# A change to a kernel

A Trainium2 kernel in raw Bass for eight cores. Each change is traced through the code before it is run; then its result is given, and at the end why.

## The inputs

From the reference program:

~~~python
kernel_name = 'mk_seq_postln_d2_jaxref_r8_e6acd0'
~~~

The reference program's inputs, by name, type and shape, before any split over the cores:

~~~text
L0_attn_x: float32 [16, 256, 256]
L0_attn_Wqkv: float32 [768, 256]
L0_attn_Wproj: float32 [256, 256]
L0_ffn_gate_w: float32 [704, 256]
L0_ffn_up_w: float32 [704, 256]
L0_ffn_down_w: float32 [256, 704]
L0_ffn_gate_s: float32 [704]
L0_ffn_up_s: float32 [704]
L0_ffn_down_s: float32 [256]
L1_attn_W_qkv: float32 [8192, 256]
L1_attn_W_z: float32 [4096, 256]
L1_attn_W_a: float32 [32, 256]
L1_attn_W_b: float32 [32, 256]
L1_attn_conv_w: float32 [8192, 1, 4]
L1_attn_A_log: float32 [32]
L1_attn_dt_bias: float32 [32]
L1_attn_norm_w: float32 [128]
L1_attn_W_out: float32 [256, 4096]
L1_ffn_gate_W_packed: int32 [2048, 128]
L1_ffn_gate_scales: float32 [2048, 8]
L1_ffn_up_W_packed: int32 [2048, 128]
L1_ffn_up_scales: float32 [2048, 8]
L1_ffn_down_W_packed: int32 [256, 1024]
L1_ffn_down_scales: float32 [256, 64]
~~~

## The kernel

This version passes the check below. Parts that the changes do not touch are left out, as marked.

~~~python
from contextlib import ExitStack
import concourse.bass as bass
from concourse import mybir
P = 128
F32 = mybir.dt.float32
F32R = mybir.dt.float32r
F16 = mybir.dt.float16
F8 = mybir.dt.float8e4
I32 = mybir.dt.int32
U8 = mybir.dt.uint8
SIGNS = 0x80808080 - (1 << 32)
ALU = mybir.AluOpType
# ... lines 13 to 16 left out
def idle_products(nc, to, weights, columns, n):
    for _ in range(n):
        nc.tensor.matmul(to, weights, columns, start=True, stop=True)
class Norm:
    def __init__(self, ctx, nc, name, tiles, groups=1, strided=False):
        def sb(what, shape):
            return ctx.enter_context(nc.sbuf_tensor(f"{name}_{what}", shape, F32))
        self.tiles, self.groups, self.strided = tiles, groups, strided
# ... lines 25 to 29 left out
        self.s_step, self.s_rstd, self.s_xn, self.s_turned, self.s_high, self.s_low = (ctx.enter_context(nc.semaphore(f"{name}_{n}")) for n in names)
    def tile(self, u, k):
        return k * self.groups + u if self.strided else u * self.tiles + k
    def part(self, columns, u):
        if self.strided:
            return columns.rearrange("p a (k g c) -> p (a k) g c", g=self.groups, c=P)[:, :, u, :]
        n = self.tiles * P
        return columns[:, :, u * n:u * n + n]
    def vector_stats(self, nc, dve, X, u):
        for k in range(self.tiles):
            last = nc.vector.bn_stats(self.stats[:, u, k, :], X[:, self.tile(u, k), :])
        last.then_inc(self.s_step, 1)
    def vector_var(self, nc, dve, u):
        dve.wait_ge(self.s_step, u * 3 + 1)
        for k in range(self.tiles):
            last = nc.vector.bn_aggr(self.mv[:, u, k, :], self.stats[:, u, k, :])
        last.then_inc(self.s_step, 1)
        dve.wait_ge(self.s_step, u * 3 + 2)
        nc.vector.tensor_scalar(self.var[:, u, :], self.mv[:, u, :, 1], LN_EPS, None, ALU.add).then_inc(self.s_step, 1)
    def gpsimd_rstd(self, nc, pool, mhalf, u):
        pool.wait_ge(self.s_step, u * 3 + 3)
        nc.gpsimd.tensor_tensor(self.rstd[:, u, :], self.var[:, u, :], mhalf[:, 0:self.tiles], ALU.pow).then_inc(self.s_rstd, 1)
    def vector_rows(self, nc, dve, X, u):
        dve.wait_ge(self.s_rstd, u + 1)
        for k in range(self.tiles):
            row = X[:, self.tile(u, k), :]
            nc.vector.tensor_scalar(row, row, self.mv[:, u, k, 0:1], self.rstd[:, u, k:k + 1], ALU.subtract, ALU.mult).then_inc(self.s_xn, 1)
    def tensor(self, nc, pe, X, pair, ident, u, odd_even):
        step = self.groups * P if self.strided else P
        for k in range(self.tiles):
            pe.wait_ge(self.s_xn, u * self.tiles + k + 1)
            for kk in range(2):
                cols = slice(kk, 256, 2) if odd_even else slice(kk * P, kk * P + P)
                last = nc.tensor.transpose(pair[:, kk, k * step:k * step + P], X[:, self.tile(u, k), cols], ident[:, :])
        last.then_inc(self.s_turned, 1)
    def scalar(self, nc, act, pair, XH, u, XT=None):
        act.wait_ge(self.s_turned, u + 1)
        if XT is not None:
            nc.scalar.activation(self.part(XT, u), self.turned(pair), ACT.Copy)
        nc.scalar.activation(self.part(XH, u), self.turned(pair), ACT.Copy).then_inc(self.s_high, 1)
    def vector_low(self, nc, dve, pair, XH, XL, u):
        dve.wait_ge(self.s_high, u + 1)
        nc.vector.tensor_tensor(self.part(XL, u), self.turned(pair), self.part(XH, u), ALU.subtract).then_inc(self.s_low, 1)
    def turned(self, pair):
        return self.part(pair, 0) if self.strided else pair
def softmax_attention(nc, c, X, XT, XH, XL, xT, w_qkv, w_proj, NB, constants, later, s_later, packed, values, to_scale):
# ... lines 76 to 78 left out
    with ExitStack() as ctx:
        def sb(name, shape, dt=F32):
            return ctx.enter_context(nc.sbuf_tensor("sa_" + name, shape, dt))
        bank = ctx.enter_context(nc.psum_tensor("sa_banks", [P, 8, 512], F32))
# ... lines 83 to 89 left out
        S = sb("scores", [P, 4, 384])
# ... lines 91 to 96 left out
        norm = Norm(ctx, nc, "sa_norm", 2, groups=2)
# ... lines 98 to 101 left out
        ctx.callback(nc.all_engine_barrier)
        ctx.callback(nc.clear_and_free_semaphores, list(s.values()))
# ... lines 104 to 146 left out
        def _(sp):
            sp.dma_start(w[:, :, 0:512], w_qkv[:, :, 0:512]).then_inc(s["qk_loaded"], 16)
            sp.dma_start(XT[:, :, 0:256], xT[:, :, 0:256]).then_inc(s["qk_loaded"], 16)
# ... lines 150 to 152 left out
            sp.dma_start(XT[:, :, 256:512], xT[:, :, 256:512]).then_inc(s["rest_loaded"], 16)
# ... lines 154 to 183 left out
        def _(pe):
            t = nc.tensor
            def project(b, k, name, at):
                for ct in range(2):
                    for kk in range(2):
                        o = k * 256 + ct * P
                        last = t.matmul(bank[:, at, ct * 256:ct * 256 + 256], w[:, kk, o:o + P], XT[:, kk, b * 256:b * 256 + 256], start=kk == 0, stop=kk == 1)
                last.then_inc(s[name], 1)
# ... lines 192 to 197 left out
            def score(n):
                b, ct, e, pair = heads(n)
                at = banks("score", n)
# ... lines 201 to 222 left out
            def turn(k):
                b, ct = divmod(k, 2)
                at = banks("turn", k)[0]
# ... lines 226 to 232 left out
            def cross(n):
                b, ct, e, pair = heads(n)
                at = banks("weigh", n)
# ... lines 236 to 270 left out
            def out_turn(b):
                at = banks("out_turn", b)[0]
# ... lines 273 to 279 left out
            def out_project(b):
                at = banks("out_project", b)[0]
# ... lines 282 to 287 left out
                last.then_inc(s["projected"], 1)
                if b:
                    pe.wait_ge(s["sums_kept"], UNITS // 2)
                    idle(2)
                    pe.wait_ge(norm.s_step, 3 * b + 1)
                    idle(2)
            def idle(n):
                idle_products(nc, bank[:, SUMS, 0:256], w[:, 0, 0:P], w[:, 1, 0:256], n)
            def turn_rows(b):
                pe.wait_ge(*before("turn_rows", b))
                norm.tensor(nc, pe, X, rows_turned(b), c["ident"], b, False)
# ... lines 299 to 308 left out
        def _(act):
            a = nc.scalar
            a.preload_act_table(ACT.Exp)
            def keep_q(b):
                act.wait_ge(s["q_done"], b + 1)
                for e in range(2):
                    a.activation(qz[:, b, :, e, :], bank[:, SUMS, :].rearrange("p (k t) -> p k t", k=2), ACT.Copy, scale=c["parity"][:, e:e + 1]).then_inc(s["q_kept"], 1)
# ... lines 316 to 320 left out
            def keep_v(b, at):
# ... lines 322 to 324 left out
                a.activation(V[:, b, :, :, 0:16], bank[:, at, :].rearrange("p (k h d) -> p k h d", k=2, d=16), ACT.Copy).then_inc(s["v_kept"], 1)
# ... lines 326 to 335 left out
            def weigh(j):
                if j < UNITS:
# ... lines 338 to 340 left out
                    at = banks("weigh", j)[0]
                    a.activation(ET[:, j % ETS, :, 0:384], bank[:, at:at + 2, 0:384], ACT.Exp, scale=-1.0).then_inc(s["exps"], 1)
                if j % 2 and 3 <= j <= UNITS + 1:
# ... lines 344 to 347 left out
                    a.activation(OT[:, g % 2, :], bank[:, SUMS, 0:256], ACT.Copy).then_inc(s["sums_kept"], 1)
            def out_turn(b):
                act.wait_ge(s["ao_turned"], b + 1)
                if b:
                    act.wait_ge(s["projected"], b)
                a.activation(aoT[:, :, :], bank[:, banks("out_turn", b)[0], :].rearrange("p (k t) -> p k t", k=2), ACT.Copy).then_inc(s["aoT"], 1)
# ... lines 354 to 361 left out
        def _(dve):
            v = nc.vector
            def score(n):
                b, ct, e, pair = heads(n)
                at = banks("score", n)
# ... lines 367 to 395 left out
            def out_project(b):
                if b == 0:
                    dve.wait_ge(s_later, 16 * len(later))
                dve.wait_ge(s["projected"], b + 1)
                rows = X[:, b * 2:b * 2 + 2, :]
                v.tensor_tensor(rows, bank[:, banks("out_project", b)[0], :].rearrange("p (t e) -> p t e", t=2), rows, ALU.add).then_inc(s["res"], 1)
                dve.wait_ge(s["res"], b + 1)
                norm.vector_stats(nc, dve, X, b)
                norm.vector_var(nc, dve, b)
            def turn_rows(b):
                norm.vector_rows(nc, dve, X, b)
            def low_rows(b):
                norm.vector_low(nc, dve, rows_turned(b), XH, XL, b)
# ... lines 409 to 412 left out
            v.memset(c["mhalf"][:, :], -0.5)
# ... lines 414 to 416 left out
            v.tensor_copy(c["ident16"][:, :], c["ident"][:, :])
# ... lines 418 to 424 left out
def gated_ffn(nc, name, c, X, XT, XH, XL, wgu, wd, scaled_by, sizes, func, gate_scale, up_scale, odd_even, out, s_stored, ahead=None, ready=None):
    IT = len(sizes)
    LAG, RING, HRING = 2, 4, 3
    whole_scale = 1.0 if scaled_by is None else Unpack.SCALE
    first_col = [sum(sizes[:i]) for i in range(IT)]
    with ExitStack() as ctx:
        def sb(what, shape, dt=F32):
            return ctx.enter_context(nc.sbuf_tensor(f"{name}_{what}", shape, dt))
        bank = ctx.enter_context(nc.psum_tensor(name + "_banks", [P, 8, 512], F32))
        gact = sb("gate_act", [P, 2, 512])
        h = sb("inter", [P, 2, 512])
# ... lines 436 to 446 stand in the diff
            guw, dnw = sb("gate_up_weights", [P, 2, 4, P]), sb("down_weights", [P, 2, 256])
        def stored(i):
            o, m = first_col[i], sizes[i]
            if scaled_by is None:
                return wgu[:, :, :, o:o + m].rearrange("p a k n -> p (a k) n"), wd[0:m, i, :]
            return wgu[:, :, :, o:o + m], wd[:, i % 2, i // 2 * 256:i // 2 * 256 + 256]
        def whole(i):
            return stored(i) if scaled_by is None else (guw[:, i % 2, :, :], dnw[:, i % 2, :])
        def high_low(i):
            if i < READY:
                return [x[:, i, :].rearrange("p (k n) -> p k n", k=4) for x in ready]
            return wH[:, i % RING, :, :], wL[:, i % RING, :, :]
        def rest_of_weights(engine, nc_engine, i):
# ... lines 460 to 464 left out
            if i >= READY:
                nc_engine.tensor_tensor(wL[:, i % RING, :, 0:m], gu, wH[:, i % RING, :, 0:m], ALU.subtract)
            nc_engine.tensor_tensor(dL[0:m, i % RING, :], dn, dH[0:m, i % RING, :], ALU.subtract).then_inc(s["w_low"], 1)
        @block.gpsimd
        def _(pool):
            g = nc.gpsimd
            for i in range(IT):
                if scaled_by is None:
# ... lines 473 to 482 left out
                    if i >= READY:
                        by = scales[:, 0:2, o:o + P].unsqueeze(2).to_broadcast([P, 2, 2, P])
                        g.tensor_tensor(guw[:, i % 2, :, :].rearrange("p (a k) n -> p a k n", a=2), gu, by, ALU.mult)
                    g.tensor_tensor(dnw[:, i % 2, :], dn, scales[:, 2, i // 2 * 256:i // 2 * 256 + 256], ALU.mult).then_inc(s["w_scaled"], 1)
            if ahead is not None:
# ... lines 488 to 495 stand in the diff
                for k in range(2):
                    sp.wait_ge(norm.s_xn, 2 * k + 2)
                    sp.dma_start(out[:, 2 * k:2 * k + 2, :], X[:, 2 * k:2 * k + 2, :]).then_inc(s_stored, 16)
                sp.wait_ge(s_stored, 32)
        @block.tensor
        def _(pe):
            t = nc.tensor
            def down(i):
# ... lines 504 to 506 left out
                    pe.wait_ge(s["w_low"], i + 1)
                for tt in range(4):
                    for k, (a, b) in enumerate(((hH, dH), (hH, dL), (hL, dH))):
                        last = t.matmul(bank[:, 4 + tt, 0:256], a[0:m, i % HRING, tt * P:tt * P + P], b[0:m, i % RING, :],
                                        start=i == 0 and k == 0, stop=i == IT - 1 and k == 2)
                    if i == IT - 1 and tt % 2:
# ... lines 513 to 520 stand in the diff
                    pe.wait_ge(s["w_high"], i + 1)
                for a, b, what, free in ((0, 0, "gated", "gate_kept"), (1, 2, "upped", "inter")):
                    if i >= 2:
                        pe.wait_ge(s[free], i - 1)
                        if m < P:
                            pe.sem_inc(s["passed"], 1)
                    n = 0
                    for w, x in ((whi, XH), (whi, XL), (wlo, XH)):
                        if w is wlo and i >= READY:
                            pe.wait_ge(s["w_low"], i + 1)
                        for kk in range(2):
                            last = t.matmul(bank[0:m, b + i % 2, :], w[:, 2 * a + kk, 0:m], x[:, kk, :], start=n == 0, stop=n == 5)
                            n += 1
                    last.then_inc(s[what], 1)
                if i >= LAG:
# ... lines 536 to 551 stand in the diff
            def split(i):
                m = sizes[i]
                gu, dn = whole(i)
                if scaled_by is not None:
                    act.wait_ge(s["w_scaled"], i + 1)
                if i >= RING:
                    act.wait_ge(s["down"], i - RING + 1)
                if i >= READY:
                    a.activation(wH[:, i % RING, :, 0:m], gu, ACT.Copy)
                a.activation(dH[0:m, i % RING, :], dn, ACT.Copy).then_inc(s["w_high"], 1)
            def high(i):
# ... lines 563 to 566 left out
                a.activation(hH[0:m, i % HRING, :], h[0:m, i % 2, :], ACT.Copy).then_inc(s["h_high"], 1)
            for i in range(2):
                split(i)
            for i, m in enumerate(sizes):
# ... lines 571 to 573 left out
                scale = whole_scale if gate_scale is None else gate_scale[0:m, i:i + 1]
                a.activation(gact[0:m, i % 2, :], bank[0:m, i % 2, :], func, scale=scale).then_inc(s["gate_kept"], 1)
                if i + 2 < IT:
                    split(i + 2)
                high(i)
                if ahead is not None and i == IT - 2:
# ... lines 580 to 588 stand in the diff
            def low(i):
                m = sizes[i]
                dve.wait_ge(s["h_high"], i + 1)
                if i >= HRING:
                    dve.wait_ge(s["down"], i - HRING + 1)
                v.tensor_tensor(hL[0:m, i % HRING, :], h[0:m, i % 2, :], hH[0:m, i % HRING, :], ALU.subtract).then_inc(s["h_low"], 1)
            if scaled_by is not None:
                for i in range(2):
                    rest_of_weights(dve, v, i)
            for i, m in enumerate(sizes):
# ... lines 599 to 603 left out
                if up_scale is None:
# ... lines 605 to 607 left out
                ins.then_inc(s["inter"], 1)
                if scaled_by is not None and i + 2 < IT:
                    rest_of_weights(dve, v, i + 2)
                low(i)
            for half in range(2):
# ... lines 613 to 626 stand in the diff
    def __init__(self, ctx, nc, packed, values):
        self.nc, self.packed, self.n = nc, packed, len(packed)
        self.words = ctx.enter_context(nc.sbuf_tensor("up_words", [P, self.n, 2048], I32))
        self.bytes = ctx.enter_context(nc.sbuf_tensor("up_bytes", [P, self.n, 512], I32))
        self.part = ctx.enter_context(nc.sbuf_tensor("up_parts", [P, 2, 512], I32))
        self.values = values
        names = ["loaded%d" % k for k in range(self.n)] + "joined parts made".split()
        self.s = {k: ctx.enter_context(nc.semaphore("s_up_" + k)) for k in names}
# ... lines 635 to 640 left out
    def vector(self, dve, i):
        v, s, (k, op) = self.nc.vector, self.s, divmod(i, self.OPS)
        four, a, b = self.bytes[:, k, :], self.part[:, 0, :], self.part[:, 1, :]
# ... lines 644 to 660 left out
K, Q, V0, V1 = range(4)
LEVELS = 7
TURNS = LEVELS - 1
class Decays:
    def __init__(self, ctx, nc, c, XT, w_ab, ab_rows, bank, spare, nbeta, NT, scratch):
        self.nc, self.c, self.XT, self.bank, self.nbeta, self.NT = nc, c, XT, bank, nbeta, NT
        self.tmp = spare[:, 0, 0:4 * NT * 32].rearrange("p (k t h) -> p k t h", k=4, t=NT)
        self.cols = spare[:, 1, 0:NT * 32]
        self.turned = ctx.enter_context(nc.sbuf_tensor("decay_rows", [P, P], F32))
        self.w, self.row = w_ab, ab_rows
        self.scratch, self.s_scratch = scratch
        self.s = {k: ctx.enter_context(nc.semaphore("s_ab_" + k)) for k in ("projected", "scalar", "vector", "cast", "turned", "kept")}
        self.ab = bank[:, 0, 0:NT * 64].rearrange("p (t n) -> p t n", n=64)
        self.first = bank[:, 1:3, :].rearrange("p b (j t) -> p (b j) t", j=2)
    def sync_store(self, sp):
        sp.wait_ge(self.s["kept"], 1)
        for tt in range(self.NT):
            sp.dma_start(self.scratch[tt // 2, :, tt % 2, :], self.turned[tt * 32:tt * 32 + 32, :]).then_inc(self.s_scratch, 16)
        sp.wait_ge(self.s_scratch, 16 * self.NT)
    def tensor_project(self, pe):
        for tile in range(self.NT):
            for kk in range(2):
                last = self.nc.tensor.matmul(self.bank[:, 0, tile * 64:tile * 64 + 64], self.XT[:, kk, tile * P:tile * P + P],
                                             self.w[:, kk, :], start=kk == 0, stop=kk == 1)
        last.then_inc(self.s["projected"], 1)
    def tensor_cast(self, pe):
        pe.wait_ge(self.s["scalar"], 6)
        for b in range(2):
            for j in range(2):
                for tt in range(2):
                    column = (2 * b + tt) * 32 + j
                    last = self.nc.tensor.transpose(self.first[:, 2 * b + j, tt * P:tt * P + P], self.cols[:, column:column + 1].to_broadcast([P, P]),
                                                    self.c["ident"][:, :])
        last.then_inc(self.s["cast"], 1)
    def tensor_turn(self, pe):
        self.nc.tensor.transpose(self.bank[:, 3, 0:P], self.cols, self.c["ident"][:, :]).then_inc(self.s["turned"], 1)
# ... lines 697 to 709 left out
    def scalar_decays(self, act):
        act.wait_ge(self.s["vector"], 3)
        self.nc.scalar.activation(self.cols.rearrange("p (t h) -> p t h", t=self.NT), self.tmp[:, 1, :, :], ACT.Exp, scale=-1.0).then_inc(self.s["scalar"], 1)
    def scalar_rows(self, act):
        act.wait_ge(self.s["turned"], 1)
        self.nc.scalar.activation(self.turned[:, :], self.bank[:, 3, 0:P], ACT.Copy).then_inc(self.s["kept"], 1)
    def vector_inputs(self, dve):
        dve.wait_ge(self.s["projected"], 1)
        self.nc.vector.tensor_tensor(self.tmp[:, 0, :, :], self.ab[:, :, 0:32], self.row[:, 0, :].unsqueeze(1).to_broadcast([P, self.NT, 32]),
                                     ALU.add).then_inc(self.s["vector"], 1)
    def vector_logs(self, dve):
# ... lines 721 to 724 left out
        v.tensor_tensor(tmp[:, 1, :, :], tmp[:, 0, :, :], self.row[:, 2, :].unsqueeze(1).to_broadcast([P, self.NT, 32]), ALU.mult).then_inc(s["vector"], 1)
# ... lines 726 to 731 left out
def linear_attention(nc, c, X, XT, XH, XL, scratch, w_in, w_out, taps, first_loads, MP2, moves, NH, NP, next_weights):
    N = NH
    NT = 4 * NP
    COPIES = 96
    with ExitStack() as ctx:
        def sb(name, shape, dt=F32):
            return ctx.enter_context(nc.sbuf_tensor(name, shape, dt))
        def sem(name):
            return ctx.enter_context(nc.semaphore(name))
        bank = ctx.enter_context(nc.psum_tensor("delta_banks", [P, 8, 512], F32))
        nbeta = sb("neg_beta_all", [P, NT, 32])
        w, wH, wL, cw, w_ab, ab_rows = first_loads
# ... lines 744 to 750 left out
        norm = sb("qk_norm", [P, 8])
# ... lines 752 to 770 left out
        oss = sb("o_sumsq", [P, 8])
        fq = sb("q_factor", [P, 2, 2, 2, 2])
        f2 = sb("q_factor2", [P, 2, 8])
        og = sb("o_gain_in", [P, 8])
        ogp = sb("o_gain_pow", [P, 8])
        gain = sb("o_gain", [P, 8])
# ... lines 777 to 793 stand in the diff
        def turned_banks(t):
            k = (PB[K], YB)[t]
            return of_half(bank[:, k:k + 2, :], 0)
        def of_half(x, t):
            return x.rearrange("p j (b t c) -> p (j b) t c", b=2, t=2)[:, :, t, :]
        def next_whole(i):
            return w[:, i, :].rearrange("p (a k n) -> p a k n", a=2, k=2)
        def keys_bank(m, b, part):
            return (YB, WB)[part] if m == 0 and b else PB[K + part]
        def sums_bank(which):
            return bank[:, PB[which], 0:4 * COPIES].rearrange("p (t n) -> p t n", t=4)
        narrow = [slice(k * 64, k * 64 + 64) for k in range(4)]
# ... lines 806 to 823 left out
        def identities(engine, lo, hi):
            blocks_of = Y16[:, lo:hi, :, :].rearrange("p l g (k t) -> p (l g k) t", k=4)
            return engine.tensor_copy(blocks_of, c["ident16"][:, :].unsqueeze(1).to_broadcast([P, (hi - lo) * 8, P]))
        @block.sync
        def _(sp):
            for i in range(NH + 3):
                if 0 < i < NH:
                    if i >= 2:
                        sp.wait_ge(s["kqv_low"], i - 1)
                    sp.dma_start(w[:, :, :], w_in[i][:, :, 0:512]).then_inc(s["kqv_loaded"], 16)
                    if i >= 2:
                        sp.wait_ge(s["conv_done"], (i - 1) * 4)
# ... lines 836 to 839 left out
                if 0 <= h < NH:
                    if h:
                        sp.wait_ge(s["z_low"], h)
                    sp.dma_start(wz[:, :, :], w_in[h][:, :, 512:768]).then_inc(s["z_loaded"], 16)
# ... lines 844 to 855 left out
                if 0 <= h:
                    if h:
                        sp.wait_ge(s["out_low"], h)
                    sp.dma_start(wo[:, :, :], w_out[h]).then_inc(s["out_loaded"], 16)
        @block.gpsimd
        def _(pool):
            g = nc.gpsimd
            def seeds(m):
                if m:
                    pool.wait_ge(s["scanned"], m * 4)
                else:
                    pool.wait_ge(decays.s["vector"], 5)
                g.tensor_copy(nbs[:, :, :].rearrange("p t (b j) -> p t b j", b=2),
                              nbeta[:, :, m * 2:m * 2 + 2].rearrange("p (b t) j -> p t b j", t=2)).then_inc(s["cols"], 1)
                pool.wait_ge(s["cols"], m + 1)
# ... lines 871 to 874 left out
            def kqv_low(m):
                pool.wait_ge(s["kqv_high"], m)
                g.tensor_tensor(wL[:, :, :], w[:, :, :], wH[:, :, :], ALU.subtract).then_inc(s["kqv_low"], 1)
            def z_low(m):
                pool.wait_ge(s["z_high"], m + 1)
                g.tensor_tensor(wzL[:, :, :], wz[:, :, :], wzH[:, :, :], ALU.subtract).then_inc(s["z_low"], 1)
            def square(m, which):
                pool.wait_ge(s["silu_done"], m * 4 + K + which + 1)
                if m:
                    pool.wait_ge(s["ss_done"], m * 2)
                elif which == 0:
                    pool.wait_ge(decays.s["scalar"], 6)
                else:
                    pool.wait_ge(decays.s["turned"], 1)
                g.tensor_tensor(sq[:, which, :], cv[:, K + which, :], cv[:, K + which, :], ALU.mult).then_inc(s["sq_done"], 1)
            def rnorm(m, which):
# ... lines 891 to 894 left out
                g.tensor_tensor(rr[:, o:o + 4], norm[:, o:o + 4], c["mhalf"][:, 0:4], ALU.pow).then_inc(s["rnorm"], 1)
            def wo_low(o):
                pool.wait_ge(s["out_high"], o + 1)
                g.tensor_tensor(woL[:, :, :], wo[:, :, :], woH[:, :, :], ALU.subtract).then_inc(s["out_low"], 1)
            def y_low(o):
                pool.wait_ge(s["y_high"], o + 1)
                g.tensor_tensor(yL[:, :, :], yT[:, :, :], yH[:, :, :], ALU.subtract).then_inc(s["y_low"], 1)
            def gain_pow(o):
                pool.wait_ge(s["gain_in"], o + 1)
                g.tensor_tensor(ogp[:, :], og[:, :], c["mhalf"][:, 0:8], ALU.pow).then_inc(s["gain_pow"], 1)
            def gain_pow_last(t):
                pool.wait_ge(s["gain_in"], N + t)
                cols = slice(4 * t, 4 * t + 4)
                g.tensor_tensor(ogp[:, cols], og[:, cols], c["mhalf"][:, 0:4], ALU.pow).then_inc(s["gain_pow"], 1)
            def next_scaled(i):
                codes, scales, s_scales, n_scales = next_weights
                if i == 0:
                    pool.wait_ge(s_scales, n_scales)
                    pool.wait_ge(s["proj"], N * 4)
                by = scales[:, 0:2, i * P:i * P + P].unsqueeze(2).to_broadcast([P, 2, 2, P])
                g.tensor_tensor(next_whole(i), codes[:, :, :, i * P:i * P + P], by, ALU.mult).then_inc(s["next_scaled"], 1)
# ... lines 916 to 926 left out
            def m16(m):
                pool.wait_ge(s["mp_done"], m * 4 + 3)
                if m:
                    pool.wait_ge(s["y_ready"], m * LEVELS)
                for k in range(2):
# ... lines 932 to 937 stand in the diff
                                ALU.is_ge, 0.0, base=0, channel_multiplier=1)
                identities(g, 3, 5)
                seeds(0)
                square(0, 0)
                square(0, 1)
                rnorm(0, 0)
                identities(g, 5, LEVELS).then_inc(s["filled"], 1)
                rnorm(0, 1)
                m16(0)
                kqv_low(1)
            def step(n):
# ... lines 949 to 956 left out
                later(kqv_low)
                output(wo_low)
                output(y_low)
                ahead(m16)
                now(z_low)
                ahead(rnorm, 1)
            def drain():
# ... lines 964 to 968 left out
                next_scaled(0)
                gain_pow_last(1)
                wo_low(last)
                next_scaled(1)
                for u in range(2):
                    after.gpsimd_rstd(nc, pool, c["mhalf"], u)
            steps(front, step, drain)
        @block.scalar
        def _(act):
            a = nc.scalar
            def scale_out(m, ct):
                act.wait_ge(s["proj"], m * 4 + ct + 1)
# ... lines 981 to 984 left out
                a.activation(cv[:, ct, :], bank[:, PB[ct], :], ACT.Copy, scale=cw[:, m % 2, ct, 3:4]).then_inc(s["conv_scaled"], 1)
            def kqv_high(m):
                act.wait_ge(s["kqv_loaded"], m * 16)
                act.wait_ge(s["proj"], m * 4)
                a.activation(wH[:, :, :], w[:, :, :], ACT.Copy).then_inc(s["kqv_high"], 1)
            def z_high(m):
                act.wait_ge(s["z_loaded"], (m + 1) * 16)
                if m:
                    act.wait_ge(s["z_done"], m * 2)
                a.activation(wzH[:, :, :], wz[:, :, :], ACT.Copy).then_inc(s["z_high"], 1)
            def wo_high(o):
                act.wait_ge(s["out_loaded"], (o + 1) * 16)
                if o:
                    act.wait_ge(s["out_done"], o * 2)
                a.activation(woH[:, :, :], wo[:, :, :], ACT.Copy).then_inc(s["out_high"], 1)
            def y_high(o):
# ... lines 1001 to 1003 left out
                a.activation(yH[:, :, :], yT[:, :, :], ACT.Copy).then_inc(s["y_high"], 1)
            def y_high_last(t):
                act.wait_ge(s["yT_kept"], (N - 1) * 2 + t + 1)
                act.wait_ge(s["out_done"], (N - 1) * 2)
                a.activation(of_half(yH, t), of_half(yT, t), ACT.Copy).then_inc(s["y_high"], 1)
            def next_high(i):
                act.wait_ge(s["next_scaled"], i + 1)
                a.activation(wH[:, i, :], w[:, i, :], ACT.Copy).then_inc(s["next_high"], 1)
            def silu(m, ct):
                act.wait_ge(s["conv_done"], m * 4 + ct + 1)
                a.activation(cv[:, ct, :], cv[:, ct, :], ACT.Silu).then_inc(s["silu_done"], 1)
            def norm_of(m, which):
                act.wait_ge(s["ss_done"], m * 2 + which + 1)
                a.activation(norm[:, 4 * which:4 * which + 4], sums_bank(which)[:, :, 0], ACT.Identity, bias=c["eps6"][:, 0:1]).then_inc(s["norm_done"], 1)
            def keep_v(m, half):
# ... lines 1019 to 1023 left out
                a.activation(VT2[:, m % 2, half, :], bank[:, 6 + half, :], ACT.Copy).then_inc(s["v_kept"], 1)
# ... lines 1025 to 1029 left out
            def keep_o(h, t):
                act.wait_ge(s["o_done"], h * 2 + t + 1)
                b = rows_bank(h, t)
                if h and t == 0:
                    if b == WB:
                        act.wait_ge(s["y_turned"], h * 2)
                    act.wait_ge(s["gain_in"], h)
                if b == WB:
                    a.activation(y[:, t, :], bank[:, b, :], ACT.Copy)
# ... lines 1039 to 1041 left out
            def keep_first(h, again):
                name = "w0b" if again else "w0a"
                act.wait_ge(s[name], h + 1)
                a.activation(W0[:, :], bank[:, WB, :], ACT.Copy).then_inc(s[name + "_kept"], 1)
            def round_v(h):
                act.wait_ge(s["v2_kept"], h + 1)
                a.activation(VR1[:, :], VT2[:, h % 2, 1, :], ACT.Copy).then_inc(s["v2_rounded"], 1)
            def keep_whole(n, lv):
# ... lines 1050 to 1052 left out
                for g in range(2):
                    ins = a.activation(TR[:, g, :], bank[:, XB[g], :], ACT.Copy)
                ins.then_inc(s["t_kept"], 1)
            def keep_x(n, lv):
                act.wait_ge(s["xt_ready"], n * TURNS + lv)
                if lv == 1:
                    a.activation(halves(flat(X16), 1, 1), halves(flat(Y16[:, 0, :, :]), 1, 1), ACT.Copy)
                a.activation(halves(flat(X16), lv, 0), packed(bank[:, XB[0], :], lv), ACT.Copy).then_inc(s["x_kept"], 1)
            def keep_t(n, lv):
                act.wait_ge(s["xt_ready"], n * TURNS + lv)
# ... lines 1063 to 1068 stand in the diff
                scale_out(0, Q)
                decays.scalar_decays(act)
                a.preload_act_table(ACT.Silu)
                silu(0, K)
                scale_out(0, V0)
                silu(0, Q)
                decays.scalar_rows(act)
# ... lines 1076 to 1078 left out
                kqv_high(1)
                silu(0, V0)
                silu(0, V1)
            def step(n):
                later, ahead, now, solving, output = heads_at(n)
                ahead(scale_out, K)
                solving(keep_first, 0)
                ahead(scale_out, Q)
# ... lines 1087 to 1090 left out
                ahead(silu, K)
                now(keep_t, 1)
                ahead(scale_out, V0)
                ahead(silu, Q)
                later(kqv_high)
# ... lines 1096 to 1141 left out
        def _(dve):
            v = nc.vector
            def conv(m, ct, lag):
                raw = bank[:, PB[ct], :].rearrange("p (s t) -> p s t", s=2)
                acc = cv[:, ct, :].rearrange("p (s t) -> p s t", s=2)
                if lag == 1:
                    dve.wait_ge(s["conv_scaled"], m * 4 + ct + 1)
                else:
                    dve.wait_ge(s["conv_step"], m * 8 + ct * 2 + lag - 1)
                v.scalar_tensor_tensor(acc[:, :, lag:256], raw[:, :, 0:256 - lag], cw[:, m % 2, ct, 3 - lag:4 - lag],
                                       acc[:, :, lag:256], ALU.mult, ALU.add).then_inc(s["conv_done" if lag == 3 else "conv_step"], 1)
            def scan(m, k):
                if k == 0:
                    if m:
                        dve.wait_ge(s["spread"], m * 16)
                    else:
                        dve.wait_ge(decays.s["cast"], 1)
# ... lines 1159 to 1162 left out
            def unit_k(m):
                dve.wait_ge(s["rk_cast"], m + 1)
                v.tensor_tensor(kn[:, :], bank[:, PB[K], :], cv[:, K, :], ALU.mult).then_inc(s["k_unit"], 1)
# ... lines 1166 to 1181 left out
            def gain_input_last(t):
                h, cols = N - 1, slice(4 * t, 4 * t + 4)
                dve.wait_ge(s["y_raw"], h * 2 + t + 1)
                v.tensor_tensor(og[:, cols], oss[:, cols], f2[:, h % 2, cols], ALU.mult).then_inc(s["gain_step"], 1)
                dve.wait_ge(s["gain_step"], N + t)
                v.tensor_scalar(og[:, cols], og[:, cols], 1.0 / 128, 1e-6, ALU.mult, ALU.add).then_inc(s["gain_in"], 1)
            def gain_of_last(t):
                cols = slice(4 * t, 4 * t + 4)
                dve.wait_ge(s["gain_pow"], N + t)
                v.tensor_tensor(gain[:, cols], ogp[:, cols], factors(N - 1)[:, cols], ALU.mult).then_inc(s["gain_done"], 1)
# ... lines 1192 to 1210 left out
            def gated_last(t):
# ... lines 1212 to 1214 left out
                dve.wait_ge(s["y_low"], h)
                v.scalar_tensor_tensor(of_half(yT, t), turned_banks(t), c["norm_w"][:, 0:1], of_half(zs[:, h % 2, :, :], t), ALU.mult, ALU.mult).then_inc(s["yT_kept"], 1)
            def y_low_last(t):
                dve.wait_ge(s["y_high"], N + t)
                v.tensor_tensor(of_half(yL, t), of_half(yT, t), of_half(yH, t), ALU.subtract).then_inc(s["y_low"], 1)
# ... lines 1220 to 1223 left out
            def next_low(i):
                dve.wait_ge(s["next_high"], i + 1)
                v.tensor_tensor(wL[:, i, :], w[:, i, :], wH[:, i, :], ALU.subtract)
            def y_low(o):
                dve.wait_ge(s["y_high"], o + 1)
                v.tensor_tensor(yL[:, :, :], yT[:, :, :], yH[:, :, :], ALU.subtract).then_inc(s["y_low"], 1)
            def gated(h, j):
                dve.wait_ge(s["zs_done"], h * 2 + 2)
                dve.wait_ge(s["y_turned"], h * 2 + j + 1)
                if h:
                    dve.wait_ge(s["y_low"], h)
                v.scalar_tensor_tensor(yT[:, j, :], bank[:, 6 + j, :], c["norm_w"][:, 0:1], zs[:, h % 2, j, :], ALU.mult, ALU.mult).then_inc(s["yT_kept"], 1)
            def add_out(h, b):
                dve.wait_ge(s["out_done"], h * 2 + b + 1)
                xs = X[:, 2 * b:2 * b + 2, :]
                v.tensor_tensor(xs, bank[:, 6 + b, :].rearrange("p (t e) -> p t e", t=2), xs, ALU.add).then_inc(s["added"], 1)
            def mask(n, lv):
# ... lines 1241 to 1243 left out
                v.tensor_tensor(Y16[:, lv, :, :].rearrange("p g (b two s) -> p g b two s", two=2, s=1 << lv)[:, :, :, 0, :],
                                bank[:, YB, :].rearrange("p (g b s) -> p g b s", g=2, s=1 << lv),
# ... lines 1246 to 1252 left out
            def residual(h, half):
# ... lines 1254 to 1256 left out
                v.tensor_tensor(RR[:, :], bank[:, WB, :], VT2[:, h % 2, half, :], ALU.add).then_inc(s["r2_kept" if half else "r1_kept"], 1)
            def solved(h, half):
                dve.wait_ge(s["c2" if half else "c1"], h + 1)
                v.tensor_tensor(W[:, half, :], bank[:, WB, :], W0[:, :], ALU.add).then_inc(s["w2_kept" if half else "w1_kept"], 1)
            def carried(h):
                dve.wait_ge(s["v2"], h + 1)
# ... lines 1263 to 1274 stand in the diff
                    conv(0, Q, lag)
                scan(0, 0)
                scan(0, 1)
                unit_k(0)
                scan(0, 2)
# ... lines 1280 to 1286 left out
            def step(n):
# ... lines 1288 to 1292 left out
                ahead(conv, K, 1)
                ahead(conv, K, 2)
                ahead(conv, K, 3)
                ahead(conv, Q, 1)
                solving(residual, 0)
                ahead(conv, Q, 2)
                output(gain_of)
                ahead(conv, Q, 3)
# ... lines 1301 to 1367 left out
        def _(pe):
            t = nc.tensor
            def project(m, ct):
                if ct == K and m:
                    pe.wait_ge(s["kqv_low"], m)
                if ct in (K, Q) and m:
                    pe.wait_ge(s["mp_done"], m * 4)
                elif m:
                    pe.wait_ge(s["v_kept"], m * 2 - (1 if ct == V0 else 0))
                for kk in range(2):
                    for k, (a, b) in enumerate(((wH, XH), (wH, XL), (wL, XH))):
                        ins = t.matmul(bank[:, PB[ct], :], a[:, kk, ct * P:ct * P + P], b[:, kk, :], start=kk == 0 and k == 0, stop=kk == 1 and k == 2)
                ins.then_inc(s["proj"], 1)
            def sums(m, which):
                pe.wait_ge(s["sq_done"], m * 2 + which + 1)
                pe.wait_ge(s["conv_done"], m * 4 + K + which + 1)
# ... lines 1384 to 1392 left out
            def turn_v(m, half):
                pe.wait_ge(s["silu_done"], m * 4 + V1 + 1)
# ... lines 1395 to 1400 left out
            def keys(m, b):
                if b == 0:
                    pe.wait_ge(s["k_unit"], m + 1)
                    pe.wait_ge(s["norm_done"], m * 2 + 2)
                    pe.wait_ge(s["silu_done"], m * 4 + Q + 1)
                elif m:
                    pe.wait_ge(s["mp_done"], m * 4 + 2)
                else:
                    pe.wait_ge(decays.s["kept"], 1)
# ... lines 1410 to 1430 left out
            def out_product(h, b, tiles=(0, 1)):
                if b == 0:
                    pe.wait_ge(s["out_low"], h + 1)
                    pe.wait_ge(s["y_low"], h + 1)
# ... lines 1435 to 1438 left out
            def out_product_last(tt):
                pe.wait_ge(s["out_low"], N)
                pe.wait_ge(s["y_low"], N + tt)
# ... lines 1442 to 1452 left out
            def gate(h, j):
                if j == 0:
                    pe.wait_ge(s["z_low"], h + 1)
                if h + 2 < N:
                    pe.wait_ge(s["conv_done"], (h + 2) * 4 + V0 + j + 1)
# ... lines 1458 to 1460 left out
                for kk in range(2):
                    for k, (a, b) in enumerate(((wzH, XH), (wzH, XL), (wzL, XH))):
                        ins = t.matmul(bank[:, 6 + j, :], a[:, kk, j * P:j * P + P], b[:, kk, :], start=kk == 0 and k == 0, stop=kk == 1 and k == 2)
                ins.then_inc(s["z_done"], 1)
            def level_left(n, lv):
# ... lines 1466 to 1471 left out
                for g in range(2):
                    for k in range(4):
                        xin = c["ident16"][:, :] if lv == 0 else Y16[:, 0, g, blocks[k]] if lv == 1 else X16[:, g, blocks[k]]
                        o = g * 256 + k * 64
                        last = t.matmul(packed(bank[:, YB, o:o + 64], lv), M16[:, g, blocks[k]], halves(xin, lv, 0), start=True, stop=True)
                last.then_inc(s["y_ready"], 1)
            def level_right(n, lv):
# ... lines 1479 to 1483 left out
                for g in range(2):
                    for k in range(4):
                        Y = Y16[:, lv, g, blocks[k]]
                        if lv == LEVELS - 1:
                            last = t.matmul(bank[:, XB[g], blocks[k]], Y, T16[:, g, blocks[k]], start=True, stop=True)
                        else:
                            o = g * 256 + k * 64
                            t.matmul(packed(bank[:, XB[0], o:o + 64], lv), T16[:, g, blocks[k]], halves(Y, lv, 0), start=True, stop=True)
                            last = t.matmul(packed(bank[:, XB[1], o:o + 64], lv), Y, halves(T16[:, g, blocks[k]], lv, 1), start=True, stop=True)
# ... lines 1493 to 1501 stand in the diff
                project(0, V0)
                project(0, V1)
                pe.wait_ge(decays.s["kept"], 1)
                idle(WB, 4)
                sums(0, 0)
                idle(WB, 3)
                sums(0, 1)
                idle(WB, 3)
                rk_cast(0)
                idle(WB, 2)
# ... lines 1512 to 1514 left out
                idle(XB[0], 4)
                pe.wait_ge(s["mp_done"], 3)
                idle(XB[0], 3)
            def products(h, lhs, rhs, done, to=WB):
# ... lines 1519 to 1523 left out
            def matrix(h, part, at):
                return lambda k: MP2[:, h % 3, k, part, at * P:at * P + P]
            def first(h, half):
                if half == 0:
# ... lines 1528 to 1531 left out
                    products(h, inverse(0), VR2[:, h % 2, :], "w0a")
                else:
                    pe.wait_ge(s["v2_rounded"], h + 1)
                    products(h, inverse(1), VR1, "w0b")
# ... lines 1536 to 1545 left out
            def rows_out(h, half):
                to = rows_bank(h, half)
                if half == 0:
                    pe.wait_ge(s["w2_kept" if to == WB else "w1_kept"], h + 1)
# ... lines 1550 to 1631 left out
                    after.tensor(nc, pe, X, after_banks[u], c["ident"], u, True)
                    idle(YB, 5, TR)
            steps(front, step, drain)
def program(nc, a, out, NB=16, NH=16):
    NT = 2 * NB
    with ExitStack() as ctx:
        def sb(name, shape, dt=F32):
            return ctx.enter_context(nc.sbuf_tensor(name, shape, dt))
        X = sb("X", [P, NT, 256])
        XT = sb("XT", [P, 2, NT * P])
        XH, XL = sb("XT_high", [P, 2, NT * P], F32R), sb("XT_low", [P, 2, NT * P], F32R)
# ... lines 1643 to 1646 left out
        s_out = ctx.enter_context(nc.semaphore("s_out"))
        scratch = (nc.dram_tensor("decay_scratch", (NT // 2, 32, 2, P), F32, kind="Internal").ap(), ctx.enter_context(nc.semaphore("s_scratch")))
        s_later = ctx.enter_context(nc.semaphore("s_later"))
# ... lines 1650 to 1655 left out
        with ExitStack() as own:
            def sw(name, shape):
                return own.enter_context(nc.sbuf_tensor(name, shape, F32))
# ... lines 1659 to 1684 left out
def _layout(i):
# ... lines 1686 to 1697 left out
    def cols(s):
# ... lines 1699 to 1722 left out
    after = np.where(r[None] > r[:, None], np.float32(1e30), np.float32(0))
# ... lines 1724 to 1740 left out
~~~

## The check

Each version is built for the chip and then run in the instruction-level simulator with its race detector on. The run must end, and the outputs must be finite and agree with the reference within bounds. A version can fail by a data race, a semaphore race, a deadlock, NaN or inf, wrong values, a read of memory that it has not written, or a refusal by the build. The simulator fills memory that was never written with NaN and refuses most reads of bytes that still belong to an earlier tile.

## Change 1, to the kernel above

~~~diff
--- before.py
+++ after.py
@@ -436,11 +436,10 @@
         hH, hL = sb("inter_high", [P, HRING, 512], F32R), sb("inter_low", [P, HRING, 512], F32R)
         wH, wL = sb("gate_up_high", [P, RING, 4, P], F32R), sb("gate_up_low", [P, RING, 4, P], F32R)
         dH, dL = sb("down_high", [P, RING, 256], F32R), sb("down_low", [P, RING, 256], F32R)
-        norm = Norm(ctx, nc, name + "_norm", 2, groups=2)
+        norm = None if out is None else Norm(ctx, nc, name + "_norm", 2, groups=2)
         names = "w_scaled w_high w_low gated upped gate_kept inter h_high h_low down down_half res passed ahead_high".split()
         s = {k: ctx.enter_context(nc.semaphore(f"{name}_s_{k}")) for k in names}
         block = ctx.enter_context(nc.Block())
-        tail_banks = [bank[:, 2 * u:2 * u + 2, 0:256] for u in range(2)]
         READY = 0 if ready is None else 2
         if scaled_by is not None:
             scales, s_scales, n_scales = scaled_by
@@ -488,8 +487,9 @@
                 whole_w, high_w, low_w = ahead
                 pool.wait_ge(s["ahead_high"], 1)
                 g.tensor_tensor(low_w, whole_w, high_w, ALU.subtract)
-            for u in range(2):
-                norm.gpsimd_rstd(nc, pool, c["mhalf"], u)
+            if norm is not None:
+                for u in range(2):
+                    norm.gpsimd_rstd(nc, pool, c["mhalf"], u)
         @block.sync
         def _(sp):
             if out is not None:
@@ -513,8 +513,6 @@
                         last.then_inc(s["down_half"], 1)
                 if i < IT - 1:
                     last.then_inc(s["down"], 1)
-            def idle(at, n):
-                idle_products(nc, bank[:, at, :], wH[:, 0, 0, :], wH[:, 1, :, :], n)
             for i, m in enumerate(sizes):
                 whi, wlo = high_low(i)
                 if i >= READY:
@@ -536,16 +534,6 @@
                     down(i - LAG)
             for i in range(IT - LAG, IT):
                 down(i)
-            if out is None:
-                idle(2, 6)
-                pe.wait_ge(norm.s_step, 1)
-                idle(2, 4)
-                pe.wait_ge(norm.s_step, 4)
-                idle(2, 4)
-                norm.tensor(nc, pe, X, tail_banks[0], c["ident"], 0, odd_even)
-                idle(2, 2)
-                norm.tensor(nc, pe, X, tail_banks[1], c["ident"], 1, odd_even)
-                idle(4, 9)
         @block.scalar
         def _(act):
             a = nc.scalar
@@ -580,9 +568,6 @@
                     a.activation(ahead[1], ahead[0], ACT.Copy).then_inc(s["ahead_high"], 1)
             if ahead is not None:
                 a.preload_act_table_set("natural_log_exp_and_others")
-            if out is None:
-                for u in range(2):
-                    norm.scalar(nc, act, tail_banks[u], XH, u, XT)
         @block.vector
         def _(dve):
             v = nc.vector
@@ -613,14 +598,13 @@
                 dve.wait_ge(s["down_half"], half + 1)
                 src, rows = bank[:, 4 + 2 * half:6 + 2 * half, 0:256], X[:, 2 * half:2 * half + 2, :]
                 v.scalar_tensor_tensor(rows, src, whole_scale, rows, ALU.mult, ALU.add).then_inc(s["res"], 1)
-                dve.wait_ge(s["res"], half + 1)
-                norm.vector_stats(nc, dve, X, half)
-                norm.vector_var(nc, dve, half)
-            for half in range(2):
-                norm.vector_rows(nc, dve, X, half)
-            if out is None:
+                if norm is not None:
+                    dve.wait_ge(s["res"], half + 1)
+                    norm.vector_stats(nc, dve, X, half)
+                    norm.vector_var(nc, dve, half)
+            if norm is not None:
                 for half in range(2):
-                    norm.vector_low(nc, dve, tail_banks[half], XH, XL, half)
+                    norm.vector_rows(nc, dve, X, half)
 class Unpack:
     SCALE = 64.0
     OPS = 5
@@ -777,17 +761,19 @@
         y = sb("y_rows", [P, 2, 512])
         yT = XT
         yH, yL = sb("y_cols_high", [P, 2, 512], F32R), sb("y_cols_low", [P, 2, 512], F32R)
+        YB, XB, WB, PB = 0, (1, 2), 3, (4, 5, 6, 7)
         decays = Decays(ctx, nc, c, XT, w_ab, ab_rows, bank, sq, nbeta, NT, scratch)
+        front_norm = Norm(ctx, nc, "in_norm", 2, groups=2)
+        front_banks = [bank[:, PB[Q + u], :].rearrange("p (a n) -> p a n", a=2) for u in range(2)]
         after = Norm(ctx, nc, "out_norm", 2, groups=2, strided=True)
         after_banks = [bank[:, 2:4, :], bank[:, 4:6, :]]
-        names = ("next_scaled next_high kqv_loaded taps_loaded0 taps_loaded1 z_loaded out_loaded out_high out_low y_high y_low kqv_high kqv_low z_high z_low cols proj conv_scaled conv_step conv_done silu_done "
+        names = ("XT_kept next_scaled next_high kqv_loaded taps_loaded0 taps_loaded1 z_loaded out_loaded out_high out_low y_high y_low kqv_high kqv_low z_high z_low cols proj conv_scaled conv_step conv_done silu_done "
                  "pair spread scanned sq_done ss_done norm_done rnorm rk_cast k_unit filled v_turned v_kept kk_done mp_done m16_done "
                  "seeded minus_i z_done zs_done y_ready y_masked t_first xt_ready x_kept t_kept w0a w0a_kept r1 r1_kept c1 "
                  "w1_kept v2 v2_kept v2_rounded w0b w0b_kept r2 r2_kept c2 w2_kept o_done y_raw o_sq y_scaled gain_step gain_in gain_pow "
                  "gain_done y_turned yT_kept out_done added q_step q_fac").split()
         s = {k: sem("s_" + k) for k in names}
         block = ctx.enter_context(nc.Block())
-        YB, XB, WB, PB = 0, (1, 2), 3, (4, 5, 6, 7)
         blocks = [slice(k * P, k * P + P) for k in range(4)]
         def rows_bank(h, half):
             return XB[half] if h == N - 1 else WB
@@ -932,6 +918,8 @@
                     g.affine_select(M16[:, k, :].rearrange("p (k t) -> p k t", k=4), MP2[:, m % 3, :, 0, k * 256:k * 256 + P], [[0, 4], [1, P]],
                                     ALU.not_equal, 1.0, base=0, channel_multiplier=-1).then_inc(s["m16_done"], 1)
             def front():
+                for u in range(2):
+                    front_norm.gpsimd_rstd(nc, pool, c["mhalf"], u)
                 g.memset(pair[:, :], 1.0).then_inc(s["pair"], 1)
                 pool.wait_ge(s["pair"], 1)
                 g.affine_select(pair[:, :].rearrange("p (b two) -> p b two", two=2), pair[:, :].rearrange("p (b two) -> p b two", two=2), [[-2, 64], [0, 2]],
@@ -1063,6 +1051,10 @@
                 a.activation(halves(flat(T16), lv, 1), packed(bank[:, XB[1], :], lv), ACT.Copy).then_inc(s["t_kept"], 1)
             def front():
                 decays.scalar_row(act)
+                for u in range(2):
+                    front_norm.scalar(nc, act, front_banks[u], XH, u)
+                for u in range(2):
+                    a.activation(front_norm.part(XT, u), front_banks[u], ACT.Copy).then_inc(s["XT_kept"], 1)
                 scale_out(0, K)
                 decays.scalar_exp(act)
                 decays.scalar_log(act)
@@ -1263,12 +1255,20 @@
                 rows = VT2[:, h % 2, 1, :]
                 v.tensor_tensor(rows, bank[:, WB, :], rows, ALU.add).then_inc(s["v2_kept"], 1)
             def front():
+                for u in range(2):
+                    front_norm.vector_stats(nc, dve, X, u)
+                    front_norm.vector_var(nc, dve, u)
+                for u in range(2):
+                    front_norm.vector_rows(nc, dve, X, u)
                 v.memset(seed[:, :, P:2 * P], 0.0)
-                identities(v, 0, 3)
+                for u in range(2):
+                    front_norm.vector_low(nc, dve, front_banks[u], XH, XL, u)
+                identities(v, 0, 2)
                 conv(0, K, 1)
                 conv(0, K, 2)
                 decays.vector_inputs(dve)
                 conv(0, K, 3)
+                identities(v, 2, 3)
                 decays.vector_logs(dve)
                 decays.vector_beta(dve)
                 for lag in (1, 2, 3):
@@ -1493,9 +1493,29 @@
                 last.then_inc(s["xt_ready"], 1)
             def idle(at, n, columns=XH):
                 idle_products(nc, bank[:, at, :], columns[:, 0, 0:P], columns[:, 0, :], n)
+            def project_half(u, rest):
+                pe.wait_ge(front_norm.s_low if rest else front_norm.s_high, u + 1)
+                cols = slice(u * 256, u * 256 + 256)
+                products = [(a, b, kk) for a, b in ((wH, XL),) for kk in range(2)] if rest else [(a, b, kk) for a, b in ((wH, XH), (wL, XH)) for kk in range(2)]
+                for i, (a, b, kk) in enumerate(products):
+                    last = t.matmul(bank[:, PB[K], cols], a[:, kk, 0:P], b[:, kk, cols], start=not rest and i == 0, stop=rest and i == 1)
+                if rest and u:
+                    last.then_inc(s["proj"], 1)
             def front():
-                project(0, K)
+                idle(WB, 6, wH)
+                for u in range(2):
+                    pe.wait_ge(front_norm.s_step, u * 3 + 1)
+                    idle(WB, 4, wH)
+                for u in range(2):
+                    front_norm.tensor(nc, pe, X, front_banks[u], c["ident"], u, False)
+                    idle(WB, 2, wH)
+                for u in range(2):
+                    project_half(u, False)
+                    if u == 0:
+                        project_half(u, True)
+                pe.wait_ge(s["XT_kept"], 2)
                 decays.tensor_project(pe)
+                project_half(1, True)
                 project(0, Q)
                 decays.tensor_cast(pe)
                 decays.tensor_turn(pe)
~~~

### Trace

1. Hunks in order.
 - `gated_ffn` builds `norm` only when `out` is given. `tail_banks`, its `idle`, the PE tail, the ACT tail and the DVE `vector_low` tail go, and Pool and DVE norm work is guarded by `norm is not None`.
 - `linear_attention` sets `YB, XB, WB, PB` earlier and adds `front_norm`, `front_banks` and semaphore `XT_kept`.
 - Pool `front` gains two `gpsimd_rstd`. ACT `front` gains two XH copies and two XT copies.
 - DVE `front` gains stats, var, rows and low, and moves identity level 2 behind `conv(0, K, 3)`.
 - PE `front` gains idles on `wH`, the transposes, and `project_half` in place of `project(0, K)`.

2. Removed block. The waits that leave are `s_step`, `s_xn`, `s_turned`, `s_high` and `dve.wait_ge(s["res"], half + 1)`, all serving the removed norm when `out is None`. The last X write there is the `scalar_tensor_tensor` that increments `res`. Does anything in the new front read X too early? The `with nc.Block()` of the FFN ends before the next function starts. The passing code already carried X, XT and XH across that point with no semaphore, for instance `project(0, K)` with `m == 0`. Remaining uses of `norm` are under `out is not None` or the new guards.

3. Bank names. `PB[Q + u]` with `Q = 1` gives banks 5 and 6. The rearrangement `"p (a n) -> p a n", a=2` gives [P, 2, 256]. In `tensor`, with `strided` False, `step` is 128, so `kk, k` in 0..1 fill all of [2, 256]. `tile(u, k) = 2u + k` covers X rows 0 to 3. `part(XH, u)` is `[:, :, u*256:u*256+256]`, the same shape. `PB` is defined before use.

4. The statistics chain. For u = 0, `s_step` goes 1, 2, 3; for u = 1 it goes 4, 5, 6. All increments come from DVE in queue order. Pool waits for 3 and 6, PE idles wait for 1 and 4. `vector_rows` waits `s_rstd` 1 and 2, which follow `var`, which follows `mv`. X is rewritten in place only after its `bn_stats` counted. `c["mhalf"]` is set in the softmax block. These waits cover each read.

5. PE transposes. Four `s_xn` increments; the waits are 1, 2 for u = 0 and 3, 4 for u = 1. The fp32 transposes write fp32 to banks 5 and 6, which nothing has used yet in this block. The idles write bank 3, and their operands are `wH[:, 0, 0:P]` and `wH[:, 0, :]`. Are those bytes written? `project(0, K)` read the same `wH` without a wait in the passing kernel, and the FFN's `ahead` pair writes a high and a low half in the earlier block.

6. Split K projection. u = 0: `wH·XH` for two kk, `wL·XH` for two kk, with start on the first; then `wH·XL` twice, stop on i == 1. That is six products in bank 4, columns 0:256. u = 1 then issues start=True in the same bank. Does that destroy the first half? The Trainium skill's PSUM page says `first_mm` clears bits over the bank and leaves data. The first half is finished by then, so its sum stays. The `wH·XL` products of u = 1 follow with start=False onto bits set by their own columns. `tensor_project` between them goes to bank 0. `proj` rises once, as before, after both halves.

7. XT. The only early reader is `decays.tensor_project`, now behind `pe.wait_ge(s["XT_kept"], 2)`; two ACT copies increment it once each. `yT = XT` is written much later, behind chains that follow `proj`.

8. Reuse of banks 5 and 6. `project(0, Q)` has no wait at m = 0 and writes bank 5. Before it PE has waited for `XT_kept` 2 (ACT reads of both banks done) and, in `project_half(1, True)`, for `s_low` 2 (DVE reads done, hence also XH and XL complete). `project(0, V0)` on bank 6 is behind the same waits.

9. ACT against DVE on one bank. ACT runs XH0 (bank 5), XH1 (bank 6), XT0 (bank 5), XT1 (bank 6). DVE low0 on bank 5 needs only `s_high` 1, and low1 on bank 6 needs only `s_high` 2. Nothing orders low0 with XT0, nor low1 with XT1. The old `scalar` did XT before the XH increment, so the pair was ordered. A 512-element fp32 subtract takes about 0.7 µs on DVE, and XH1 about 0.6 µs on ACT, so overlap is possible. Both accesses are reads and cannot change any value. The skill's PSUM page says reads against reads in one bank and quadrant do raise a collision on silicon, so this is a real chip hazard. Whether the simulator's detector counts two reads as a conflict is not shown. This stays open as the main risk.

10. Deadlock. PE: s_step (DVE), s_xn (DVE after Pool), s_high (ACT), s_low (DVE), XT_kept (ACT). ACT waits `s_turned`, then `proj` in `scale_out(0, K)` only after both XT copies. DVE reaches `conv(0, K, 1)`, which needs `scale_out`, only after both low steps. Pool's new waits need only DVE's first instructions. The chain has no cycle in the printed lines. The body of `scalar_row` is left out; it was already first on ACT.

11. Identity level 2 moves later on DVE but still lies inside `front`, ahead of the masks DVE itself issues on `Y16`. PE reads of masked levels come after those.

12. Transpose order. `odd_even` in the FFN is no longer used, and the front passes False. The value that `program` gave is in left-out lines, so agreement with the layout of `w_in` cannot be settled here; nothing printed contradicts it.

13. Build. New buffers total a few hundred bytes per partition, and seven semaphores are added here. All Pool operands are SBUF; the PSUM reads are on ACT and DVE, with one PSUM operand each.

14. Weighing. No value, ordering of a write, or wait count fails in the printed lines. The riskiest reuse is `project(0, Q)` on bank 5, closed by `pe.wait_ge(s["XT_kept"], 2)` together with the `s_low` wait. The unordered ACT and DVE reads of banks 5 and 6 could be reported as a bank conflict, with the layout argument a smaller second risk. The forecast is a pass, with a data race as the main alternative.

Verdict before the run: it passes the check (chance of passing: 64 in 100).

### Result

The version failed with a data race.

~~~text
PsumBankConflict: PSUM bank conflict (core 0): Activation READ(delta_banks) and the earlier DVE READ(delta_banks) both use PSUM bank 5, partitions 0-31, and nothing orders them: the earlier instruction is DVE instruction #219 and engine Activation is only synchronized with DVE instructions through #217.
Prior Instruction I-3679 : DVE TensorTensor wait:S[in_norm_high_kept]>=1 out=[dt.float32r@XT_low_set:[[1024, 128], [512, 2], [1, 256]]] in=[dt.float32@delta_banks_set+2560:[[4096, 128], [1, 512]], dt.float32r@XT_high_set:[[1024, 128], [512, 2], [1, 256]]] op=AluOpType.subtract  update:S[in_norm_low_kept]++1
Current Instruction I-2119 : ACT Activation out=[dt.float32@XT_set:[[1024, 128], [512, 2], [1, 256]]] in=[dt.float32@delta_banks_set+2560:[[4096, 128], [1, 512]], 0, 1, 0] func=ActivationFunctionType.Copy  update:S[s_XT_kept]++1
~~~

## Trying a fix

Step 9 already found this fault: DVE #219 is `low0`, counted by `in_norm_low_kept`, and the Activation is `XT0`, both on bank 5. ACT's view through #217 stops short of it. Bank 6 has the same gap; a wait for `s_low` before each XT copy closes both.

~~~diff
--- before.py
+++ after.py
@@ -1055,4 +1055,5 @@
                     front_norm.scalar(nc, act, front_banks[u], XH, u)
                 for u in range(2):
+                    act.wait_ge(front_norm.s_low, u + 1)
                     a.activation(front_norm.part(XT, u), front_banks[u], ACT.Copy).then_inc(s["XT_kept"], 1)
                 scale_out(0, K)
~~~

Each XT copy now follows the DVE subtract on its own bank, 5 or 6. The subtracts need only `s_high` 1 and 2, which ACT raises before its first new wait, so no cycle forms. PE's wait for `XT_kept` 2 stays reachable, and no buffer or semaphore is added. The remaining risk is a fault that the first one hid, such as the transpose order fixed by `False` or a conflict in left-out lines. A pass is likely. Chance of passing: 85 in 100.

The patched version passed the check.

The pass confirms that a wait for `s_low` orders both read pairs and that no second fault was hidden, in the simulator; the patched version was not run on a chip. It cures the fault. `XT_kept` 2 now also follows the second subtract, so `decays.tensor_project` can no longer overlap that subtract. For half 0, passing `XT` to `front_norm.scalar` would order the pair without a new wait.

## Why change 1 failed

The rule is on the Trainium skill's PSUM page and in the message: two engines in one bank and quadrant need an order, reads included. In the FFN tail before the change, `Norm.scalar` with `XT` put the XT copy ahead of the XH copy that increments `s_high`, which ordered the pair. The page reports wrong data and an error for overlapping ScalarE and VectorE reads, so a chip is exposed too.

The trace in hindsight. Step 9 left its finding open because "Whether the simulator's detector counts two reads as a conflict is not shown", and step 14 ranked it below a pass. That assumed, without support, that a checker might forgive two reads. The check runs with a race detector, and the page counts read pairs among the collisions.

Step 9's "Both accesses are reads and cannot change any value" is false on a chip: the page reports that colliding reads mostly return wrong data. Step 14's "No value, ordering of a write, or wait count fails" leaves out the order of reads, which was what failed. Step 2's list of the waits that leave misses the `s_rstd` wait in `vector_rows`; it too served only the removed norm, so nothing follows from the gap. Step 5's tie of the FFN's `ahead` pair to `wH` is not shown in the printed lines. The second risk, step 12's layout argument, is not a fault: the patched version keeps the same `False` and passes. The bank reuse in step 8 and the start flags in step 6 hold on recount.

To carry over. When a change splits or reorders ACT and DVE reads of a PSUM bank, check that every pair of reads by the two engines in one bank and quadrant is ordered; a read pair without an order is a conflict, though neither read depends on the other's result.
